# A change to a kernel

A Trainium2 kernel in raw Bass. Each change is traced through the code before it is run; then its result is given, and at the end why.

## The inputs

From the reference program:

~~~python
kernel_name = 'mk_gnn_resnorm_d1_gnn_r8_bcbf58'
_drawn_inputs = setup_inputs
def setup_inputs(seed: int=0):
    np.random.seed(seed)
    _w = jnp.asarray
    def _rec_inputs():
        import jax
        import jax.numpy as jnp
        _gk = jax.random.key(seed)
        x = -0.000202 + 1 * jax.random.normal(jax.random.fold_in(_gk, 1), (6250, 128), jnp.float32)
        src = jax.random.randint(jax.random.fold_in(_gk, 2), (200000,), 0, 6250, jnp.int32)
        dst = jnp.minimum((6250 * jax.random.uniform(jax.random.fold_in(_gk, 3), (200000,)) ** 2.0).astype(jnp.int32), 49999)
        _o = jnp.argsort(dst, stable=True)
        src = src[_o]
        dst = dst[_o]
        edge_attr_128 = -5.16925e-05 + 1.00005 * jax.random.normal(jax.random.fold_in(_gk, 11), (200000, 128), jnp.float32)
        return (x, src, dst, edge_attr_128)
    x, src, dst, edge_attr_128 = _rec_inputs()
    def _L0_gnn_setup():
        import jax, jax.numpy as jnp
        import numpy as np
        N = 6250
        E = 100000
        D = 128
        DE = 128
        L = 3
        key = jax.random.key(seed)
        ks = jax.random.split(key, 10)
        s = 0.05
        return dict(x=jax.random.normal(ks[0], (N, D), jnp.float32), edge_index=jax.random.randint(ks[1], (2, E), 0, N, jnp.int32), edge_attr=jax.random.normal(ks[2], (E, DE), jnp.float32), W=jax.random.normal(ks[3], (L, D, D), jnp.float32) * s, att_src=jax.random.normal(ks[4], (L, D), jnp.float32) * s, att_dst=jax.random.normal(ks[5], (L, D), jnp.float32) * s, W_e=jax.random.normal(ks[6], (L, DE, D), jnp.float32) * s, att_edge=jax.random.normal(ks[7], (L, D), jnp.float32) * s, bias=jnp.zeros((L, D), jnp.float32), ln_gamma=jnp.ones((L, D), jnp.float32), ln_beta=jnp.zeros((L, D), jnp.float32))
    _L0_gnn_all = _L0_gnn_setup()
    _L0_gnn_in = {k: v for k, v in _L0_gnn_all.items() if k in ('W', 'att_src', 'att_dst', 'W_e', 'att_edge', 'bias', 'ln_gamma', 'ln_beta')}
    del _L0_gnn_all
    return {'x': x, 'src': src, 'dst': dst, 'edge_attr_128': edge_attr_128, 'L0_gnn_W': _L0_gnn_in['W'], 'L0_gnn_att_src': _L0_gnn_in['att_src'], 'L0_gnn_att_dst': _L0_gnn_in['att_dst'], 'L0_gnn_W_e': _L0_gnn_in['W_e'], 'L0_gnn_att_edge': _L0_gnn_in['att_edge'], 'L0_gnn_bias': _L0_gnn_in['bias'], 'L0_gnn_ln_gamma': _L0_gnn_in['ln_gamma'], 'L0_gnn_ln_beta': _L0_gnn_in['ln_beta']}
def setup_inputs(seed=0):
    import zlib
    import numpy as np
    out = dict(_drawn_inputs(seed))
    spreads = {'L0_gnn_bias': (0.0, 0.1), 'L0_gnn_ln_gamma': (1.0, 0.2), 'L0_gnn_ln_beta': (0.0, 0.1)}
    factors = {'edge_attr_128': 3.713,
     'L0_gnn_att_dst': 51.869,
     'L0_gnn_W_e': 3.459,
     'L0_gnn_att_edge': 3.673}
    for name, (base, spread) in spreads.items():
        noise = np.random.default_rng([zlib.crc32(name.encode()), seed]).standard_normal(out[name].shape)
        drawn = base * np.exp(spread * noise) if base else spread * noise
        out[name] = jnp.asarray(drawn.astype(out[name].dtype))
    for name, factor in factors.items():
        out[name] = (out[name] * factor).astype(out[name].dtype)
    return out
~~~

## The kernel

This version passes the check below. Parts that the changes do not touch are left out, as marked.

~~~python
import numpy as np
import concourse.bass as bass
from concourse import mybir
from contextlib import ExitStack
FP32 = mybir.dt.float32
INT32 = mybir.dt.int32
BF16 = mybir.dt.bfloat16
ALU = mybir.AluOpType
ACT = mybir.ActivationFunctionType
AX = mybir.AxisListType
P = 128
N, E, D, L = 6250, 200000, 128, 3
# ... lines 13 to 71 left out
def build(nc, x, ei, chunk_last, edge_attr, w, wt, wet, att, params, out):
# ... lines 73 to 90 left out
    with ctx:
        sb, ps_, sem = tensors(ctx)
        banks = [ps_(f"bank{i}") for i in range(8)]
        ident = sb("ident", [P, P])
        identb = sb("identb", [P, P], BF16)
# ... lines 96 to 109 left out
        with ExitStack() as st:
# ... lines 111 to 220 left out
            t_stored = [sem("l_t_stored0"), sem("l_t_stored1")]
# ... lines 222 to 241 left out
            def bc_group(a, c):
                return a[:, bass.ds(c * CT, CT)].unsqueeze(2).broadcast_to([P, CT, D])
            def bc_param(l, c):
                return par[:, bass.ds(l, 1), c, :].broadcast_to([P, CT, D])
# ... lines 246 to 267 left out
            with nc.Block() as block:
# ... lines 269 to 474 left out
                        for k in range(slots):
                            if k % HG == 0:
                                pool.wait_ge(s["slots_free"], 2 * g + 1 + k // HG)
                                pool.sem_inc(s["pool_paused"], 1)
                            p.indirect_dma_start(ring[:, h * G + k, 0:ROW], None, table,
                                                 bass.IndirectOffsetOnAxis(ixs[:, h, k:k + 1], 0))\
                                .then_inc(tail_gathered if last and k >= HG else gathered[h], 16)
                    def layer_start(l):
                        pool.wait_ge(s["table_stored"], 16 * NQ * (l + 1))
                        pool.sem_inc(s["pool_paused"], 1)
                    p.iota(iota_row[:, :], [[1, P]], base=0, channel_multiplier=0,
                           allow_small_or_imprecise_dtypes=True).then_inc(z["consts_made"], 1)
                    p.iota(iota_col[:, :], [[1, 1]], base=0, channel_multiplier=1,
                           allow_small_or_imprecise_dtypes=True).then_inc(z["consts_made"], 1)
                    p.iota(vid[:, :], [[P, NBK]], base=0, channel_multiplier=1,
                           allow_small_or_imprecise_dtypes=True).then_inc(z["consts_made"], 1)
                    p.iota(vid2[:, :], [[G, NSB]], base=0, channel_multiplier=1,
                           allow_small_or_imprecise_dtypes=True).then_inc(z["consts_made"], 1)
                    p.iota(sel[:, :, 0:NSB], [[P, NBK], [-G, NSB]], base=0, channel_multiplier=1,
                           allow_small_or_imprecise_dtypes=True).then_inc(z["consts_made"], 1)
                    p.iota(sel[:, :, NSB:NU], [[P, NBK], [0, 1]], base=-VT, channel_multiplier=1,
                           allow_small_or_imprecise_dtypes=True).then_inc(z["consts_made"], 1)
                    p.memset(ones_row[:, :], 1.0).then_inc(z["consts_made"], 1)
                    p.memset(ones[:, :], 1.0).then_inc(z["consts_made"], 1)
                    p.memset(basis[:, :], -ALPHA).then_inc(z["consts_made"], 1)
                    p.memset(zeros[:, :], 0.0).then_inc(z["consts_made"], 1)
                    p.memset(ident[:, :], 0.0).then_inc(z["consts_made"], 1)
                    pool.wait_ge(z["consts_made"], 11)
                    p.affine_select(out=ident[:, :], in_=ident[:, :], compare_op=ALU.not_equal, fill=1.0,
                                    base=0, pattern=[[-1, P]], channel_multiplier=1).then_inc(z["consts_made"], 1)
                    p.affine_select(out=basis[:, :], in_=basis[:, :], compare_op=ALU.not_equal, fill=1.0 - ALPHA,
                                    base=0, pattern=[[-1, P]], channel_multiplier=1).then_inc(z["consts_made"], 1)
                    pool.wait_ge(z["consts_made"], 13)
                    p.affine_select(out=basis[:, :], in_=basis[:, :], compare_op=ALU.not_equal, fill=D ** -0.5,
                                    base=1 - P, pattern=[[0, P]], channel_multiplier=1).then_inc(z["consts_made"], 1)
                    pool.wait_ge(z["consts_made"], 14)
                    p.affine_select(out=basis[:, :], in_=basis[:, :], compare_op=ALU.not_equal, fill=0.0,
                                    base=1 - P, pattern=[[1, P]], channel_multiplier=0).then_inc(z["consts_made"], 1)
                    pool.wait_ge(z["chunks_known"], 1)
                    for i, (b0, b1) in enumerate(PASSES):
                        for b in range(b0, b1):
                            p.indirect_dma_start(eit[:, b, :], None, ei, bass.IndirectOffsetOnAxis(cvb[:, b:b + 1], 0))\
                                .then_inc(ints_gathered[i], 16)
                    layer_start(0)
                    for h in range(2):
                        superblock(0, 0, h)
                        for b in range(2):
                            pool.wait_ge(t_stored[b], 16 * ((h + 1) * (EPS_ // 2) + (EXTRA + 2 - b) // 2))
                        p.indirect_dma_start(traw[:, h, :], None, tnat, bass.IndirectOffsetOnAxis(cvi[:, h:h + 1], 0))\
                            .then_inc(t_first[h], 16)
                    with pool.Fori(1, NP2 - 1) as pr:
                        for h in range(2):
                            superblock(0, pr, h)
                    for h in range(2):
                        superblock(0, NP2 - 1, h, h == 1)
                    with pool.Fori(1, L) as l:
                        layer_start(l)
                        with pool.Fori(0, NP2 - 1) as pr:
                            for h in range(2):
                                superblock(l, pr, h)
                        for h in range(2):
                            superblock(l, NP2 - 1, h, h == 1)
                    pool.wait_ge(s["x_again"], 16)
                    pool.sem_inc(s["pool_paused"], 1)
                    with pool.Fori(0, NCK) as c:
                        p.tensor_tensor(group(xagain, c), group(xagain, c), bc_param(L - 1, 2), ALU.add)\
                            .then_inc(s["x_beta"], 1)
                    for j, (t0, n) in enumerate(QUADS):
                        pool.wait_ge(s["x_turned_kept"], L * NQ + j + 1)
                        if j >= 2:
                            pool.wait_ge(s["sums_made"], j - 1)
                        pool.sem_inc(s["pool_paused"], 1)
                        turned = xt[:, j % 2, 0:n * P].rearrange("p (t c) -> p t c", c=P)
                        p.tensor_tensor(xsq[j % 2][:, 0:n, :], turned, turned, ALU.mult).then_inc(s["turned_squared"], 1)
                @block.tensor
                def _(pe):
                    t = nc.tensor
                    words = [pe.alloc_register(f"word{k}") for k in range(NWORD)]
                    def pause():
                        pe.sem_inc(s["pe_paused"], 1)
                    def t_product(c, par, p=P):
                        pe.wait_ge(s["ea_kept"], c + 1)
                        pe.wait_ge(s["t_kept"], c)
                        for k in range(SUB):
                            last = t.matmul(banks[5][0:p, k * L:(k + 1) * L], eat[:, par, k * p:(k + 1) * p],
                                            vcol[:, :], start=True, stop=True)
                        last.then_inc(s["t_made"], 1)
                    def turn_group(c, jpar, gi, p=P, p_before=P):
                        if not isinstance(c, int) or c >= 2:
                            pe.wait_ge(s["ea_kept"], c - 1)
                        for k in range(SUB):
                            last = t.transpose(banks[6 + gi][:, k * p:(k + 1) * p],
                                               ea[0:p, jpar, gi * SUB + k, :], ident[0:p, 0:p])
                        last.then_inc(s["ea_turned"], 1)
                        if not isinstance(c, int) or c >= 1:
                            t_product(c - 1, 1 - gi, p_before)
                    def turn_item(j, jpar, loads):
                        pe.wait_ge(ea_loaded[jpar], 16 * loads)
                        rest, after_rest = (isinstance(j, int) and j == k for k in range(2))
                        for gi in range(NGRP):
                            turn_group(2 * j + gi, jpar, gi, RP if rest else P,
                                       RP if rest or (after_rest and gi == 0) else P)
                    def transform(l):
                        def product(j):
                            pe.wait_ge(s["x_turned_kept"], l * NQ + j + 1)
                            if isinstance(l, int) and j == 0:
                                pe.wait_ge(z["wx_made"], 1)
                            if isinstance(l, int) and j == 2:
                                pe.wait_ge(z["chunks_known"], 1)
                            if j >= 3:
                                pe.wait_ge(s["h_kept"], l * NQ + j - 2)
                            pause()
                            for k in range(QUADS[j][1]):
                                last = t.matmul(product_of(j, k), xt[:, j % 2, k * P:(k + 1) * P], wx[:, bass.ds(l, 1), :],
                                                start=True, stop=True)
                            last.then_inc(s["h_made"], 1)
                        for j, (t0, n) in enumerate(QUADS):
                            if isinstance(l, int):
                                for i, (first, _) in enumerate(X_PARTS):
                                    if first == t0:
                                        pe.wait_ge(x_loaded[i], 16)
                            else:
                                pe.wait_ge(s["u_made"], (l - 1) * NT + t0 + n)
                            if j >= 2:
                                pe.wait_ge(s["x_turned_kept"], l * NQ + j - 1)
                            pause()
                            for k in range(n):
                                last = t.transpose(banks[j % 2][:, k * P:(k + 1) * P], nodes[:, t0 + k, 0:D], ident[:, :])
                            last.then_inc(s["x_turned"], 1)
                            if j:
                                product(j - 1)
                        product(NQ - 1)
                        pe.wait_ge(s["h_kept"], (l + 1) * NQ)
                        pause()
                    def pick(B, bi, taken=None):
                        b0, n = BATCH[bi]
                        tiles = [pe.snap(tile_of(pe, words, b0 + k)) for k in range(n)]
                        pe.wait_ge(s["hot_t_made"], B + 2)
                        if bi == 0:
                            pe.wait_ge(s["d_taken"], taken + 1)
                        for k in range(n):
                            last = t.matmul(banks[2][:, (b0 + k) * 3:(b0 + k) * 3 + 3], hot_t[:, bi % 2, k * P:(k + 1) * P],
                                            dsplit[:, bass.ds(tiles[k], 1), :], start=True, stop=True)
                        last.then_inc(s["d_picked"], 1)
                    def chain(gu, h, n, edges=None):
                        back = brow if n == G else tbrow
                        pe.wait_ge(s["logits_cols"], gu + 1)
                        if edges is not None:
                            pe.wait_ge(s["ea_kept"], edges)
                        pause()
                        t.transpose(banks[6][0:n, 0:P], scol[:, 0:n], ident[:, :]).then_inc(s["logits_rows"], 1)
                        pe.wait_ge(s["prefix_max"], gu + 1)
                        pause()
                        t.transpose(banks[7][0:1, 0:n], fmax[0:n, P - 1:P], ident[0:n, 0:n]).then_inc(s["tails_row"], 1)
                        pe.wait_ge(s["carry_row"], gu + 1)
                        pause()
                        t.transpose(banks[6][0:n, 0:1], crow[:, h, 0:n], ident[0:1, 0:1]).then_inc(s["carry_cols"], 1)
                        pe.wait_ge(s["suffix_max"], gu + 1)
                        pause()
                        t.transpose(banks[7][0:1, 0:n], bmax[0:n, 0:1], ident[0:n, 0:n]).then_inc(s["heads_row"], 1)
                        pe.wait_ge(s["back_row"], gu + 1)
                        pause()
                        t.transpose(banks[6][0:n, 0:1], back[:, h, 1:n + 1], ident[0:1, 0:1]).then_inc(s["back_cols"], 1)
                        pe.wait_ge(s["w_rows"], gu + 1)
                        pe.wait_ge(s["maxima_made"], gu + 1)
                        pause()
                        t.transpose(banks[7][:, 0:n], wrow[0:n, :], ident[0:n, 0:n])
                        t.transpose(banks[7][:, n:2 * n], lastmax[0:n, :], ident[0:n, 0:n])
                        for k in range(L):
                            last = t.transpose(banks[7][:, (2 + k) * n:(3 + k) * n], tirow[0:n, h, k * P:(k + 1) * P],
                                               ident[0:n, 0:n])
                        last.then_inc(s["w_cols"], 1)
                        pe.wait_ge(s["w_cols"], gu + 1)
                        pe.sem_inc(s["struct_used"], 1)
                        pe.wait_ge(s["carry_factor"], gu + 1)
                        t.matmul(banks[6][:, 0:1], ones_row[:, :], drop[:, 1:2], start=True, stop=True)\
                            .then_inc(s["factor_spread"], 1)
                        if edges is not None:
                            pe.wait_ge(s["fcol_made"], gu + 1)
                        pause()
                    def visits(l, pr, h, q, edges, picks):
                        g = l * NSB + 2 * pr + h
                        nxt = (2 * pr + h + 1) * 2 * NWORD
                        for bi, (b0, n) in enumerate(BATCH):
                            B = l * DLAYER + (2 * pr + h + 1) * DSB + q * NBT + bi
# ... lines 660 to 705 left out
                    for l in range(L):
# ... lines 707 to 709 left out
                        last = t.matmul(banks[2][:, l * DC:(l + 1) * DC], bcol[:, l:l + 1].broadcast_to([P, P]),
# ... lines 711 to 731 left out
                    for b in range(NBK):
                        last = t.matmul(banks[4][:, 0:NU], cb[:, b:b + 1].broadcast_to([P, P]), sel[:, b, :],
# ... lines 734 to 743 left out
                    for l in range(1, L):
                        last = t.matmul(banks[3][:, (l - 1) * WXW:l * WXW],
                                        gb[:, l - 1, 1:2].broadcast_to([P, P]), wx[:, l, :], start=True, stop=True)
# ... lines 747 to 798 left out
                def _(act):
# ... lines 800 to 918 left out
                    act.dma_start(tnat[0:whole, :].rearrange("(c p) f -> p c f", p=P),
                                  zeros[:, :].unsqueeze(1).broadcast_to([P, NCH // P, L * P])).then_inc(z["t_cleared"], 16)
# ... lines 921 to 968 left out
                def _(dve):
# ... lines 970 to 1007 left out
                    def keep_h(l, j):
                        t0, n = QUADS[j]
                        if isinstance(l, int):
                            dve.wait_ge(s["h_made"], j + 1)
                            for k in range(0, n, 2):
                                m = min(2, n - k)
                                pair = banks[2 + 2 * (j % 3) + k // 2][:, 0:m * WXW].rearrange("p (t c) -> p t c", c=WXW)
                                last = v.tensor_tensor(hbuf[:, t0 + k:t0 + k + m, :], pair,
                                                       shift[:, 0:1, :].broadcast_to([P, m, WXW]), ALU.add)
# ... lines 1017 to 1178 left out
                    def visits(l, pr, h, q, picks):
# ... lines 1180 to 1193 left out
                        def one_hots(bi):
                            b0, n = BATCH[bi]
                            v.tensor_tensor(hot[:, b0 % 8:b0 % 8 + n, :], banks[1][:, 0:P].unsqueeze(1).broadcast_to([P, n, P]),
                                            rdcol[:, bass.ds(first + q * HG + b0, n)].unsqueeze(2).broadcast_to([P, n, P]),
# ... lines 1198 to 1301 left out
                    v.tensor_copy(bext[:, :, 0:DC], basis[:, 0:DC].unsqueeze(1).broadcast_to([P, L, DC]))
                    v.tensor_copy(identb[:, :], ident[:, :])
# ... lines 1304 to 1323 left out
                    link(v.tensor_tensor(cmp, vid[:, :].unsqueeze(2).broadcast_to([P, NBK, NT]),
                                         nrow[:, 1:NT + 1].unsqueeze(1).broadcast_to([P, NBK, NT]), ALU.is_ge))
# ... lines 1326 to 1329 left out
                    link(v.tensor_tensor(cmp2, vid2[:, :].unsqueeze(2).broadcast_to([G, NSB, NT]),
                                         nrow[0:G, 1:NT + 1].unsqueeze(1).broadcast_to([G, NSB, NT]), ALU.is_ge))
# ... lines 1332 to 1345 left out
                    def masks(i):
# ... lines 1347 to 1353 left out
                        link(v.tensor_tensor(rel, dst, n128[:, b0:b1].unsqueeze(2).broadcast_to([P, nb, P]), ALU.subtract))
# ... lines 1355 to 1472 left out
~~~

## The check

Each version is built for the chip and then run in the instruction-level simulator with its race detector on. The run must end, and the outputs must be finite and agree with the reference within bounds. A version can fail by a data race, a semaphore race, a deadlock, NaN or inf, wrong values, a read of memory that it has not written, or a refusal by the build. The simulator fills memory that was never written with NaN and refuses most reads of bytes that still belong to an earlier tile. The race detector takes semaphore waits and drains, with what follows from them, as order. Queue order serves between TensorE's matmuls and transposes, except in the row-tile case below; on another engine it does not order a compute instruction's write after an earlier compute instruction's read, whatever the distance. It also counts as data races, when nothing orders them, two engines on one PSUM bank and 32-partition quadrant, reads included; two matmuls from different row tiles of one tiling mode into one bank and quadrant; and two Pool instructions in which different Q7 cores both read or both write the same 16 partitions, the cores being counted from each operand's start partition. A wait on an engine's compute instruction covers its earlier compute instructions. Most reads of SBUF or PSUM bytes last written under another tensor's name are refused, padding included.

## Change 1, to the kernel above

~~~diff
--- before.py
+++ after.py
@@ -555,6 +555,8 @@
                     def t_product(c, par, p=P):
                         pe.wait_ge(s["ea_kept"], c + 1)
                         pe.wait_ge(s["t_kept"], c)
+                        t.matmul(banks[5][:, P:4 * P], identb[:, :], identb[:, :].unsqueeze(1).broadcast_to([P, 3, P]),
+                                 start=True, stop=True)
                         for k in range(SUB):
                             last = t.matmul(banks[5][0:p, k * L:(k + 1) * L], eat[:, par, k * p:(k + 1) * p],
                                             vcol[:, :], start=True, stop=True)
~~~

### Trace

1. There is one hunk, in `t_product`. After the waits on `ea_kept` and `t_kept` it adds a TensorE matmul: output `banks[5][:, P:4 * P]`, stationary `identb[:, :]` (bf16), moving `identb` broadcast to `[P, 3, P]`, with `start=True, stop=True`. It touches bank 5 columns 128 to 511 on all 128 partitions. No semaphore, buffer or count is altered.

2. Operand legality. The output is 3 × 128 = 384 columns. If the banks are fp32, as the 4 × P columns of `banks[j % 2][:, k * P:(k + 1) * P]` imply for 2 KiB, bytes 512 to 2047 are written, so the output ends exactly at the bank edge and stays inside one bank. Both operands are the same bf16 SBUF tensor, with 128 rows and 128 stationary columns, and the moving count 384 is below 512. The moving operand repeats through a zero step in a free dimension; dim 0 still steps one row. The output is `[128, 384]` against `[128, 3, 128]`: equal element counts. The code already has a 2-D output with a 3-D moving operand in `dsplit[:, bass.ds(tiles[k], 1), :]`, though with a middle size of 1, so that is only partial support. No printed rule refuses the form.

3. Does the write hurt the T products? They are written at `banks[5][0:p, k * L:(k + 1) * L]` from column 0, with L = 3. Overlap with column 128 would need SUB above 42. `banks[6 + gi][:, k * p:(k + 1) * p]` puts SUB blocks of 128 columns in one bank, so SUB is at most 4 and the products end by column 12. Disjoint.

4. Accumulation bits. `start=True` clears the written-bits of the whole bank on every quadrant written, as the Trainium skill's PSUM page states. Could that break an open group? Each T product is itself `start=True, stop=True`, one matmul per column block, so nothing is accumulated after the clear. A group open elsewhere in bank 5 would already have its bits cleared by the existing T products on full chunks. The clear adds no new hazard there.

5. Collision with the reader of bank 5. For c = 0 the wait is `t_kept >= 0`, which holds at once; for c = 1 it is `t_kept >= 1`, for a middle c it is c. The new matmul stands after that wait, at the same place as the first product, so the evacuation of chunk c-1 is covered. The evacuation of chunk c follows `last.then_inc(s["t_made"], 1)`, and matmuls complete in program order, so that increment comes after the new write. For the rest chunk `p` is RP while the new write covers 128 partitions; the wait on the previous reader covers those quadrants too.

6. The other printed user of bank 5 is `transform`: `keep_h` reads `banks[2 + 2 * (j % 3) + k // 2]`, which is bank 5 for j = 1, k = 2. Can a T product meet that read? `transform` ends with `pe.wait_ge(s["h_kept"], (l + 1) * NQ)`, so every such read is finished. In the opposite direction, products of a later transform follow on the same queue; the last T evacuation is ordered by unchanged code. Whether omitted lines keep data in columns 128 to 511 cannot be seen; the printed `pick` uses bank 2, `chain` banks 6 and 7, and the one-hots bank 1.

7. Row tiles. The new matmul contracts 128 rows, and `eat[:, par, ...]` also spans all partitions. No two different row tiles of one mode meet in bank 5. The transposes with RP rows go to banks 6 and 7.

8. Is `identb` written before the first read? The writer is the Vector prologue: `v.tensor_copy(identb[:, :], ident[:, :])`, under the same name. If `transform(0)` precedes the turns, `product(2)` waits for `chunks_known` and the transform ends on `h_kept >= NQ`; `keep_h` is Vector work, and a wait on it covers earlier Vector instructions. The call order and the increment of `ea_kept` lie in omitted lines. Since `transform` uses banks 5, 6 and 7, the turns must be kept apart from it. This stays the one residual risk, a race or an unwritten read, with nothing printed that shows it.

9. Liveness and values. No increment is added or removed, so no wait count moves. The new columns hold three finite identities that no printed line reads.

10. Weighing: the riskiest access is the new read of `identb` on TensorE, probably covered by the waits in `transform(0)`; the bank 5 write is closed by `pe.wait_ge(s["t_kept"], c)`. The forecast is a pass, with extra TensorE work as the only effect.

Verdict before the run: it passes the check (chance of passing: 83 in 100).

### Result

The version passed the check. It also gave the right result on a Trainium2 chip.

## Why change 1 passed

A near version failed with a data race:

~~~text
PsumBankConflict: PSUM bank conflict (core 0): Activation READ(bank5) and the earlier PE WRITE(bank5) both use PSUM bank 5, partitions 0-31, and nothing orders them: the earlier instruction is PE instruction #130 and engine Activation is only synchronized with PE instructions through #129.
Prior Instruction I-9492 :  PE Matmult out=[dt.float32@bank5_set+128:[[512, 128], [1, 384]]] in=[dt.bfloat16@identb_set:[[128, 128], [0, 3], [1, 128]], dt.bfloat16@identb_set:[[128, 128], [1, 128]]] start_tensor_calc=True stop_tensor_calc=True tile_size=(128, 128) tile_position=(0, 0) 
[cut]
~~~

From that version to this one:

~~~diff
--- before.py
+++ after.py
@@ -556,11 +556,10 @@
                         pe.wait_ge(s["ea_kept"], c + 1)
                         pe.wait_ge(s["t_kept"], c)
+                        t.matmul(banks[5][:, P:4 * P], identb[:, :], identb[:, :].unsqueeze(1).broadcast_to([P, 3, P]),
+                                 start=True, stop=True)
                         for k in range(SUB):
                             last = t.matmul(banks[5][0:p, k * L:(k + 1) * L], eat[:, par, k * p:(k + 1) * p],
                                             vcol[:, :], start=True, stop=True)
                         last.then_inc(s["t_made"], 1)
-                    def warm():
-                        t.matmul(banks[5][:, P:4 * P], identb[:, :], identb[:, :].unsqueeze(1).broadcast_to([P, 3, P]),
-                                 start=True, stop=True)
                     def turn_group(c, jpar, gi, p=P, p_before=P):
                         if not isinstance(c, int) or c >= 2:
@@ -578,5 +577,4 @@
                             turn_group(2 * j + gi, jpar, gi, RP if rest else P,
                                        RP if rest or (after_rest and gi == 0) else P)
-                            warm()
                     def transform(l):
                         def product(j):
~~~

The riskiest place is bank 5, which the Scalar engine reads to evacuate the T products (the near version's message names "Activation READ(bank5)"). The added matmul writes `banks[5][:, P:4 * P]`, other columns of the same bank, and disjoint columns do not help: by the Trainium skill's PSUM page, two engines collide per bank and 32-partition quadrant.

Two lines enclose the new write. Before it, `pe.wait_ge(s["t_kept"], c)` holds TensorE until the earlier chunks' results have been taken. After it, `last.then_inc(s["t_made"], 1)` stands on a later TensorE matmul; matmuls complete in program order, and the check says a wait on an engine's compute instruction covers its earlier compute instructions. So a reader waiting on `t_made` is ordered after the new write too.

The near version issued the identical matmul from `warm()`, after every `turn_group` call in `turn_item`, which from c = 1 on is after the `t_made` increment that the reader waits on. The message shows this: Activation is synchronized "through #129", while the identb matmul writing bank 5 at offset 128 is PE "#130". Nothing released #130 to the reader. Moving it between the `t_kept` wait and the `t_made` increment removes that race. Its columns meet no T product, which start at column 0, and each T product has its own `start=True, stop=True`, so the cleared bits cost nothing.

The trace in hindsight. The forecast was right. Step 5 decided it: wait on `t_kept` before, `t_made` increment after, with in-order completion; the near version's message fits this, since its reader was ordered only through #129, just before the added matmul; the reader's own wait is in lines left out. Step 6 counted bank 5 correctly: 2 + 2 × 1 + 1 = 5 for j = 1, k = 2. Step 3's bound is right as well: SUB at most 4, so 4 × 3 = 12 columns, below 128. Steps 6 and 8 rested on left-out lines, as they said: other uses of bank 5, the call order and the increment of `ea_kept`. The pass settles those doubts for the simulator, `identb` being written before its first read among them; the 3-D moving operand of step 2 was also accepted.

To carry over. When a matmul is added that writes spare columns of a PSUM bank another engine evacuates, check that it stands after the wait for the previous evacuation and before the matmul whose increment releases the next one; disjoint columns give no protection.
